# Eight-image chain of linear attention, 3x3 convolutions and routed expert bottleneck

A Trainium2 kernel in raw Bass, and a series of changes to it. Each change is traced through the code, then its result is given.

The kernel pipelines eight images: on each engine but GpSimd, `iteration(f, attn, back)` runs its share of conv2, L1 and routing for image `f`, attention and conv1 for image f + 1, and projection, L3 and output for image f - 1. TensorE writes PSUM banks held in pairs by four `Ring` objects, whose tables name the semaphore count that frees each bank, while ScalarE and VectorE empty them. In conv1, ScalarE writes a `SLOPE`-scaled copy of each 512-token chunk into one of three `y1` buffers, VectorE writes the high part `y1_h` and then takes the maximum in place, and GpSimd or VectorE subtracts the two into `y1_l`. The depthwise convolution is six units and 50 tap steps per image on VectorE (34 for the last image), spread over the places of `steps_at`, with ScalarE doing some first taps and the closing Relu. Semaphores whose counts grow with the image order the engines.

## The inputs

The reference program's inputs, by name, type and shape:

~~~text
x: float32 [8, 64, 64, 48]
L0_conv_w_qkv: float32 [48, 144]
L0_conv_b_qkv: float32 [144]
L0_conv_w_ln: float32 [48, 48]
L0_conv_b_ln: float32 [48]
L0_conv_bn_gamma: float32 [48]
L0_conv_bn_beta: float32 [48]
L0_conv_bn_mean: float32 [48]
L0_conv_bn_var: float32 [48]
L0_conv_w1: float32 [1, 1, 96, 96]
L0_conv_b1: float32 [96]
L0_conv_w2: float32 [3, 3, 96, 96]
L0_conv_b2: float32 [96]
L0_conv_w3: float32 [1, 1, 96, 48]
L0_conv_b3: float32 [48]
L1_conv_dw_kernel: float32 [3, 3, 1, 48]
L1_conv_dw_bias: float32 [48]
L1_conv_pw_kernel: float32 [1, 1, 48, 48]
L1_conv_pw_bias: float32 [48]
L1_conv_gamma: float32 [48]
L1_conv_beta: float32 [48]
L1_conv_moving_mean: float32 [48]
L1_conv_moving_var: float32 [48]
L2_conv_Wr: float32 [48, 4]
L2_conv_br: float32 [4]
L2_conv_Wpw: float32 [4, 48, 192]
L2_conv_bpw: float32 [4, 192]
L2_conv_Wdw: float32 [4, 3, 3, 192]
L2_conv_bdw: float32 [4, 192]
L2_conv_Wpwl: float32 [4, 192, 48]
L2_conv_bpwl: float32 [4, 48]
L2_conv_g1: float32 [192]
L2_conv_b1: float32 [192]
L2_conv_m1: float32 [192]
L2_conv_v1: float32 [192]
L2_conv_g2: float32 [192]
L2_conv_b2: float32 [192]
L2_conv_m2: float32 [192]
L2_conv_v2: float32 [192]
L2_conv_g3: float32 [48]
L2_conv_b3: float32 [48]
L2_conv_m3: float32 [48]
L2_conv_v3: float32 [48]
L3_conv_dw_kernel: float32 [3, 3, 1, 48]
L3_conv_dw_bias: float32 [48]
L3_conv_pw_kernel: float32 [1, 1, 48, 48]
L3_conv_pw_bias: float32 [48]
L3_conv_gamma: float32 [48]
L3_conv_beta: float32 [48]
L3_conv_moving_mean: float32 [48]
L3_conv_moving_var: float32 [48]
~~~

## The kernel

This version passes the check below. Parts that the changes do not touch are left out, as marked.

~~~python
from contextlib import ExitStack
import concourse.bass as bass
from concourse import mybir
F32 = mybir.dt.float32
F32R = mybir.dt.float32r
ALU = mybir.AluOpType
ACT = mybir.ActivationFunctionType
AX = mybir.AxisListType
IMAGES, H, W, C = 8, 64, 64, 48
C2 = 2 * C
TOKENS = H * W
PAIRS = H // 2
HALF = TOKENS // 2
WQ = 4
RUN = W // WQ
EXPERTS = 4
M = 192
M1 = 128
M2 = M - M1
TAPS = 9
WP = W + 2
BANK = 512
CHUNKS = TOKENS // BANK
PCHUNKS = HALF // BANK
ROWS = BANK // W
Q_AT, X_AT, K_AT, TOK = 0, C, 2 * C, 3 * C + 1
SUMS = 2 * C + 1
BN_EPS = 1e-3
SLOPE = 0.2
L0, L1, L3, L2 = 0, 1, 2, 3
Z_VAR, Z_GAMMA, Z_MEAN, Z_BETA, Z_BLN, Z_B3, Z_B2 = range(7)
Z_ROWS = 7
T_VAR, T_GAMMA, T_MEAN, T_BETA = 0, 3, 6, 9
T_DWB1, T_PWB1, T_DWB3, T_PWB3 = 12, 13, 14, 15
T_S1, T_S3, T_BPWL = 16, 28, 40
T_ROWS = 44
U_VAR, U_GAMMA, U_MEAN, U_BETA, U_BPW, U_BDW, U_WDW = 0, 2, 4, 6, 8, 12, 16
U_ROWS = U_WDW + EXPERTS * TAPS
Y_DW, Y_DWB, Y_B1, Y_B3 = 0, 2 * TAPS, 2 * TAPS + 2, 2 * TAPS + 4
Y_ALL = Y_B3 + 1
E_BOTTOM, E_OTHER, E_ALL = M1, M1 + M2, M1 + 3 * M2
BEHIND = 128 - C2
APART = C2 - BEHIND
B_COPIES, WT_COPIES, X2_COPIES = 7, 16, 4
X_LOADS = 3 * WQ
Y1_BUFFERS = 3
class Ring:
    def __init__(self, banks, readers, first_free=False):
        assert len(readers) % 2 == 0
        self.banks, self.readers, self.first_free = banks, readers, first_free
    def bank(self, k):
        return self.banks[k % 2]
# ... lines 53 to 59 left out
class Chain:
    def __init__(self, sem, each):
        self.sem, self.each = sem, each
    def begin(self, engine, image):
        self.engine, self.image, self.k = engine, image, 0
    def __call__(self, instruction):
        instruction.then_inc(self.sem, 1)
        self.k += 1
        self.engine.wait_ge(self.sem, self.image * self.each + self.k)
    def end(self):
        assert self.k == self.each, self.k
def columns(ap, offset, dims):
    return bass.AP(ap.tensor, ap.offset + offset, [list(ap.ap[0])] + [list(d) for d in dims])
def twice(row_ap):
    (rs, rn), (es, en) = row_ap.ap
    return bass.AP(row_ap.tensor, row_ap.offset, [[rs, rn], [0, 2], [es, en]])
def conv_chain_kernel(nc, a, out):
    ctx = ExitStack()
    with ctx:
        def sb(name, shape, dt=F32):
            return ctx.enter_context(nc.sbuf_tensor(name, shape, dt))
        def sem(name):
            return ctx.enter_context(nc.semaphore(name))
        def row(name):
            return a[name].rearrange("(o n) -> o n", o=1)
# ... lines 85 to 141 left out
        def scratch(partitions, width):
            at = scratch_used[0]
            scratch_used[0] += width
            assert scratch_used[0] <= (H + 2) * WP
            return h1a_flat[0:partitions, at:at + width]
        tab0, tab96, tab192 = scratch(Z_ROWS, C2), scratch(T_ROWS, C2), scratch(U_ROWS, M)
        wqkv, wln, w1a, w1b = scratch(C + 1, 3 * C), scratch(C, C), scratch(C, C2), scratch(C2 + 1, C2)
# ... lines 149 to 153 left out
        wt_beside = {n: [ot[0:C2, (2 * k + part) * 3 * C2:(2 * k + part + 1) * 3 * C2].rearrange("p (k o) -> p k o", k=3)
                         for part in range(2)] for k, n in enumerate((L1, L3))}
        w2_f, wt_f = scratch(C2, TAPS * C2), scratch(C2, 6 * C2)
        banks = [ctx.enter_context(nc.psum_tensor(f"bank{n}", [128, BANK], F32)) for n in range(8)]
        norm_loaded = sem("norm_loaded")
        first_loaded, w2_loaded, loaded = sem("first_loaded"), sem("w2_loaded"), sem("loaded")
        wt_placed = sem("wt_placed")
        cleared, masks_ready = sem("cleared"), sem("masks_ready")
        prep_pe, prep_dve, prep_act = (sem(n) for n in ("prep_pe", "prep_dve", "prep_act"))
        x_loaded = sem("x_loaded")
        xt_done, qk_done, g_done, m2_done, xqt_done = (sem(n) for n in ("xt_done", "qk_done", "g_done", "m2_done", "xqt_done"))
        conv1_done, conv2_done, w3_done, l1_done = (sem(n) for n in ("conv1_done", "conv2_done", "w3_done", "l1_done"))
        rw_done, expand_done, project_done, l3_done, outt_done = (sem(n) for n in ("rw_done", "expand_done", "project_done", "l3_done", "outt_done"))
        xcm_ready, squared, q4_ready, root_q, root_k = (sem(n) for n in ("xcm_ready", "squared", "q4_ready", "root_q", "root_k"))
        norm_q, norm_k = sem("norm_q"), sem("norm_k")
        u_ready, q_scaled, k_scaled = sem("u_ready"), sem("q_scaled"), sem("k_scaled")
        gt_ready, w1_ready = sem("gt_ready"), sem("w1_ready")
        xq_ready, y1_slope, y1_max, y1h_ready, y1l_ready, y1l_last = (
            sem(n) for n in ("xq_ready", "y1_slope", "y1_max", "y1h_ready", "y1l_ready", "y1l_last"))
        y2_slope, y2_ready, v_ready, ah1_ready, al1_ready = (sem(n) for n in ("y2_slope", "y2_ready", "v_ready", "ah1_ready", "al1_ready"))
        b_copied = {n: (sem(f"b{n}_first_copied"), sem(f"b{n}_rest_copied")) for n in (L1, L3)}
        x2_ready, x2h_ready, x2l_ready, x2_copied = (sem(n) for n in ("x2_ready", "x2h_ready", "x2l_ready", "x2_copied"))
        mean_ready, rwz_ready, rw_ready = (sem(n) for n in ("mean_ready", "rwz_ready", "rw_ready"))
        tap1_ready = sem("tap1_ready")
        diag_ready, taps_done = sem("diag_ready"), sem("taps_done")
        h1b_ready, h1a_ready, h2_ready = (sem(n) for n in ("h1b_ready", "h1a_ready", "h2_ready"))
        v3_ready, ah3_ready, al3_ready = (sem(n) for n in ("v3_ready", "ah3_ready", "al3_ready"))
        sync_waits = sem("sync_waits")
        outc_ready, ot_ready, stored = sem("outc_ready"), sem("ot_ready"), sem("stored")
        attn_chain, attn2_chain = Chain(sem("attn_chain"), 5), Chain(sem("attn2_chain"), 2)
        weight_chain = Chain(sem("weight_chain"), 11)
        rk_ready, mean_sum, pc_ready = sem("rk_ready"), sem("mean_sum"), sem("pc_ready")
        project_weight_chain = Chain(sem("project_weight_chain"), 4)
        tap_step = sem("tap_step")
        A_XT, A_QK, A_G, A_M2, A_XQ = 0, 4, 12, 13, 14
        ring_a = Ring(banks[0:2], [(xcm_ready, 4, n + 1) for n in range(4)]
                      + [(squared, 16, 2 * n + 2) for n in range(8)]
                      + [(gt_ready, 2, 2), (w1_ready, 1, 1)]
                      + [(xq_ready, CHUNKS, n + 1) for n in range(CHUNKS)])
        B_W3, B_L1, B_RW, B_HALO, B_E = 0, 4, 8, 9, 10
        ring_b = Ring(banks[2:4], [(v_ready, PCHUNKS, n + 1) for n in range(PCHUNKS)]
                      + [(x2_ready, PCHUNKS, n + 1) for n in range(PCHUNKS)]
                      + [(rwz_ready, 1, 1), (h1b_ready, 6, 2)]
                      + [(h1b_ready, 6, n + 3) for n in range(4)] + [(h1a_ready, 8, n + 1) for n in range(8)])
        C_1, C_2 = 0, 8
        ring_c = Ring(banks[4:6], [(y1_max, CHUNKS, n + 1) for n in range(CHUNKS)]
                      + [(y2_ready, CHUNKS, n + 1) for n in range(CHUNKS)])
        D_P, D_L3, D_OUT = 0, 4, 8
        ring_d = Ring(banks[6:8], [(ah3_ready, PCHUNKS, n + 1) for n in range(PCHUNKS)]
                      + [(outc_ready, PCHUNKS, n + 1) for n in range(PCHUNKS)]
                      + [(ot_ready, 4, n + 1) for n in range(4)], first_free=True)
        UNIT_ROWS = 2 * ROWS
        OTHER_UNITS = PAIRS // UNIT_ROWS
        UNITS = OTHER_UNITS + H // UNIT_ROWS
        FIRST_STEPS, PAIR_STEPS = 2 * TAPS, 2 * (TAPS - 1)
        TAP_STEPS = FIRST_STEPS + (UNITS - 2) // 2 * PAIR_STEPS
        BY_CONV1, BY_CONV2, BY_PROJECT = 0, CHUNKS, 2 * CHUNKS
        steps_at = (0,) * CHUNKS + (8, 5, 5, 5, 5, 4, 4, 4) + (2, 1, 3, 4)
        assert sum(steps_at) == TAP_STEPS
        def unit(n):
            if n < OTHER_UNITS:
                r0 = n * UNIT_ROWS
                return h1b, dwb[:, r0:r0 + UNIT_ROWS, :], 1, r0
            r0 = (n - OTHER_UNITS) * UNIT_ROWS
            return h1a, dwa[:, r0:r0 + UNIT_ROWS, :], 0, r0
        def tap_input(n, t):
            src, _, _, r0 = unit(n)
            return src[:, r0 + t // 3:r0 + t // 3 + UNIT_ROWS, t % 3:t % 3 + W]
        def tap_of_step(s):
            if s < FIRST_STEPS:
                return s % 2, s // 2
            pair, rest = divmod(s - FIRST_STEPS, PAIR_STEPS)
            return 2 + 2 * pair + rest % 2, 1 + rest // 2
        def last_step(n):
            return FIRST_STEPS + n // 2 * PAIR_STEPS - 1 + n % 2
        def finished_at(place):
            done = sum(steps_at[:place])
            return [n for n in range(UNITS) if done < last_step(n) <= done + steps_at[place]]
        PE_UNITS = (2, 3)
        PE_CHUNKS = len(PE_UNITS) * UNIT_ROWS * W // BANK
        PE_BANKS = (0, 1, 4, 5)
        tap_diag = tok[:, :, :, :].rearrange("p b i c -> p (b i c)")[:, 0:TAPS * 128]
        loads, first_loads = [], []
        def load(dst, src):
            loads.append((dst, src))
        def both(table, r0, rows, src):
            return table[r0:r0 + rows, :].rearrange("r (a c) -> r a c", a=2), twice(src)
        for r0, name in ((Z_VAR, "bn_var"), (Z_GAMMA, "bn_gamma"), (Z_MEAN, "bn_mean"), (Z_BETA, "bn_beta"),
                         (Z_BLN, "b_ln"), (Z_B3, "b3")):
# ... lines 243 to 250 left out
        NORM_LOADS = 9
# ... lines 252 to 261 left out
        for r0, name in ((T_S1, "L1_conv_dw_kernel"), (T_S3, "L3_conv_dw_kernel")):
            dw = a[name].rearrange("h w o c -> h (w o) c")
            for g, (even, odd) in enumerate(((1, 2), (0, 1), (None, 0), (2, None))):
                for par, kh in enumerate((even, odd)):
                    if kh is not None:
                        load(tab96[r0 + 3 * g:r0 + 3 * g + 3, par * C:(par + 1) * C], dw[kh])
# ... lines 268 to 279 left out
        br_row = row("L2_conv_br")
        load(br[:, :], bass.AP(br_row.tensor, br_row.offset, [[0, 128], [1, EXPERTS]]))
        for r0, name in ((U_VAR, "L2_conv_v1"), (U_VAR + 1, "L2_conv_v2"), (U_GAMMA, "L2_conv_g1"),
                         (U_GAMMA + 1, "L2_conv_g2"), (U_MEAN, "L2_conv_m1"), (U_MEAN + 1, "L2_conv_m2"),
                         (U_BETA, "L2_conv_b1"), (U_BETA + 1, "L2_conv_b2")):
            load(tab192[r0:r0 + 1, :], row(name))
        for r0, rows, src in ((U_BPW, EXPERTS, a["L2_conv_bpw"]), (U_BDW, EXPERTS, a["L2_conv_bdw"]),
                              (U_WDW, EXPERTS * TAPS, a["L2_conv_Wdw"].rearrange("e h w m -> (e h w) m"))):
            load(tab192[r0:r0 + rows, :], src)
        cleared_tiles = [w1b, tab96, w3eo]
        def y1_tokens(k):
            return columns(y1[:, :, :], (k % Y1_BUFFERS) * BANK, [[WQ, PAIRS], [1, WQ], [128, 4]])
        def bank_tokens(bank):
            return columns(bank, 0, [[WQ, PAIRS], [1, WQ], [128, 4]])
        def y1_view(tile, k):
            par, i0 = k // 4, 4 * (k % 4)
            return columns(tile[:, :, :], (1 + par) * WP + 1 + i0, [[2 * WP, PAIRS], [RUN, WQ], [1, 4]])
        def tokens(at, outer=()):
            return columns(tok[:, :, :, :], at, [*outer, [TOK, 2 * RUN], [1, C]])
        def token(par, i, at, n):
            return tok[:, par, i, at:at + n]
        def after(engine, semaphore, value):
            if not isinstance(value, int) or value > 0:
                engine.wait_ge(semaphore, value)
        marks = {}
        H1B_WRITES, H1A_WRITES = 6, 8
        POOL_CHUNKS = CHUNKS - 1
        BEFORE = -1
        expand_beside = {BEFORE: (0, 1), 7: (), 8: (9, 10, 11), **{k: (k + 2,) for k in range(7)}}
        block = ctx.enter_context(nc.Block())
        @block.vector
        def _(dve):
            for n, tile in enumerate(cleared_tiles):
                nc.vector.memset(tile[:], 0.0).then_inc(cleared, 1)
            steps = [0]
# ... lines 315 to 330 left out
            def fold_norm(inv, shift, gamma, mean, beta):
                step(nc.vector.reciprocal(inv, inv))
                step(nc.vector.tensor_tensor(inv, inv, gamma, ALU.mult))
                step(nc.vector.tensor_tensor(shift, inv, mean, ALU.mult))
                step(nc.vector.tensor_tensor(shift, beta, shift, ALU.subtract))
# ... lines 336 to 444 left out
            def norms_end(image):
# ... lines 446 to 449 left out
                q = tokens(Q_AT)
                nc.vector.tensor_tensor(q, q, columns(r[:, :, :], 0, [[1, 2 * RUN], [0, C]]), ALU.mult).then_inc(q_scaled, 1)
                attn2_chain.end()
            def sums_out(image):
                bank = ring_a.bank(A_G)
                dve.wait_ge(g_done, image + 1)
                nc.vector.tensor_copy(gt[:, :], bank[0:SUMS, 0:C]).then_inc(gt_ready, 1)
                nc.vector.tensor_tensor(gm[:, :], bank[0:SUMS, 0:C], gram_mask[:, :], ALU.mult).then_inc(gt_ready, 1)
            def conv1_weights(image):
# ... lines 459 to 464 left out
                nc.vector.tensor_scalar(w1_cur[0:C, :], bank[0:C, 0:C2], rk[:, 0:1], None, ALU.mult).then_inc(w1_ready, 1)
            def depthwise_at(image, place, steps=slice(None)):
                if image is not None:
                    done = sum(steps_at[:place])
                    chosen = range(done, done + steps_at[place])[steps]
                    depthwise(image, chosen.start, chosen.stop)
            def depthwise(image, s0, s1, skipped=0):
                for s in range(s0, s1):
# ... lines 473 to 478 left out
                    if n >= 2 and t == 1:
                        dve.wait_ge(tap1_ready, (UNITS - 2) * image + n - 1 - (len(PE_UNITS) if skipped else 0))
                    if t == 0:
                        nc.vector.tensor_scalar(dst, tap_input(n, 0), weight, dyn[:, Y_DWB + c:Y_DWB + c + 1],
# ... lines 483 to 487 left out
            def halo_out(f):
                bank = ring_b.bank(B_HALO)
                dve.wait_ge(expand_done, 13 * f + 1)
                for n, (half, r) in enumerate(((slice(0, M2), PAIRS + 1), (slice(M2, M1), 0))):
                    nc.vector.tensor_scalar(h1b[half, r, 1:W + 1], bank[half, n * W:(n + 1) * W],
                                            dyn[half, Y_B1 + 1:Y_B1 + 2], 0.0, ALU.add, ALU.max).then_inc(h1b_ready, 1)
            def h1b_rows(f, n):
                par, g = n % 2, n // 2
                r0 = 1 + 2 * ROWS * g + par
                dve.wait_ge(expand_done, 13 * f + n + 2)
                nc.vector.tensor_scalar(h1b[:, r0:r0 + 2 * ROWS - 1:2, 1:W + 1],
                                        ring_b.bank(B_E + n)[:, :].rearrange("p (j w) -> p j w", w=W),
                                        dyn[:, Y_B1 + 1:Y_B1 + 2], 0.0, ALU.add, ALU.max).then_inc(h1b_ready, 1)
            def conv1_out(image, f):
                if image is not None:
                    after(dve, l3_done, PCHUNKS * (image - 1))
                    after(dve, x2_copied, 16 * X2_COPIES * image)
                if f is not None:
                    halo_out(f)
                for k in range(BEFORE, CHUNKS + 1):
                    for n in expand_beside[k] if f is not None else ():
                        if n < 4:
                            h1b_rows(f, n)
                    if k < 1 or image is None:
                        continue
                    depthwise_at(f, BY_CONV1 + k - 1)
                    dve.wait_ge(y1_slope, CHUNKS * image + k)
                    bank, buffer = ring_c.bank(C_1 + k - 1)[0:C2, :], (k - 1) % Y1_BUFFERS
                    nc.vector.tensor_tensor(y1_view(y1_h, k - 1), bank_tokens(bank), y1_tokens(k - 1), ALU.max).then_inc(y1h_ready, 1)
                    dve.wait_ge(y1h_ready, CHUNKS * image + k)
                    nc.vector.tensor_tensor(y1[:, buffer, :], bank, y1[:, buffer, :], ALU.max).then_inc(y1_max, 1)
                if image is not None:
                    dve.wait_ge(y1_max, CHUNKS * image + CHUNKS)
                    dve.wait_ge(y1h_ready, CHUNKS * image + CHUNKS)
                    nc.vector.tensor_tensor(y1_view(y1_l, CHUNKS - 1), y1_tokens(CHUNKS - 1),
                                            y1_view(y1_h, CHUNKS - 1).bitcast(F32), ALU.subtract).then_inc(y1l_last, 1)
            def conv2_out(f, back):
                for k in range(CHUNKS):
                    low = k // 2 - 1 if k >= 3 and k % 2 == 1 else None
                    if low is None:
                        depthwise_at(back, BY_CONV2 + k)
                    else:
                        depthwise_at(back, BY_CONV2 + k, steps=slice(0, 1))
                        l1_low_part(f, low)
                        depthwise_at(back, BY_CONV2 + k, steps=slice(1, None))
                    dve.wait_ge(y2_slope, CHUNKS * f + k + 1)
                    dst = y2[(k // 2) % 2][:, (k % 2) * BANK:(k % 2 + 1) * BANK]
                    nc.vector.scalar_tensor_tensor(out=dst, in0=ring_c.bank(C_2 + k)[0:C2, :],
                                                   scalar=col0[:, Z_B2:Z_B2 + 1], in1=dst,
                                                   op0=ALU.add, op1=ALU.max).then_inc(y2_ready, 1)
                    if k >= 2 and k % 2 == 0:
                        w3_out(f, k // 2 - 1)
            def w3_out(f, m):
                dve.wait_ge(w3_done, PCHUNKS * f + m + 1)
                if m >= 2:
                    dve.wait_ge(ah1_ready, PCHUNKS * f + m - 1)
                x_in = columns(xcm[0:C2, :], m * ROWS * WQ, [[1, ROWS * WQ], [128, RUN]])
                nc.vector.scalar_tensor_tensor(
                    out=v[:, m % 2, :].rearrange("p (a b) -> p a b", b=RUN),
                    in0=ring_b.bank(B_W3 + m)[0:C2, :].rearrange("p (a b) -> p a b", b=RUN),
                    scalar=col0[:, Z_B3:Z_B3 + 1], in1=x_in, op0=ALU.add, op1=ALU.add).then_inc(v_ready, 1)
            def l1_low_part(f, m):
                dve.wait_ge(ah1_ready, PCHUNKS * f + m + 1)
                low_part(a_h[L1], a_l[L1], v, m).then_inc(al1_ready, 1)
            def low_part(hi, lo, src, m):
                rows = slice(m * ROWS + 1, (m + 1) * ROWS + 1)
                return nc.vector.scalar_tensor_tensor(
                    out=lo[:, rows, 1:W + 1], in0=src[:, m % 2, :].rearrange("p (j w) -> p j w", w=W), scalar=0.0,
                    in1=hi[:, rows, 1:W + 1].bitcast(F32), op0=ALU.max, op1=ALU.subtract)
            def l3_low_part(b, m):
                dve.wait_ge(v3_ready, PCHUNKS * b + m + 1)
                dve.wait_ge(ah3_ready, PCHUNKS * b + m + 1)
                low_part(a_h[L3], a_l[L3], v, m).then_inc(al3_ready, 1)
            def x2_low_part(f, m):
                dve.wait_ge(x2h_ready, PCHUNKS * f + m + 1)
                rows = slice(m * ROWS, (m + 1) * ROWS)
                nc.vector.tensor_tensor(x2_l[:, rows, :], y1[:, m % 2, :].rearrange("p (j w) -> p j w", w=W),
                                        x2_h[:, rows, :].bitcast(F32), ALU.subtract).then_inc(x2l_ready, 1)
# ... lines 566 to 571 left out
            def route(f):
                dve.wait_ge(rw_done, f + 1)
                nc.vector.tensor_tensor(rwz[:, :], ring_b.bank(B_RW)[:, 0:EXPERTS], br[:, :], ALU.add).then_inc(rwz_ready, 1)
# ... lines 575 to 579 left out
            def mix_weights(f):
                weight_chain.begin(dve, f)
                dve.wait_ge(rw_ready, f + 1)
                weight_chain(nc.vector.tensor_tensor(prod[:, :, :], lin[:, :, :], columns(rw[:, :], 0, [[0, Y_ALL], [1, EXPERTS]]), ALU.mult))
                weight_chain(nc.vector.tensor_reduce(dyn[:, :], prod[:, :, :], axis=AX.X, op=ALU.add))
                weight_chain(nc.vector.tensor_tensor(dyn[:, :], dyn[:, :], lin_const[:, :], ALU.add))
# ... lines 586 to 591 left out
                weight_chain.end()
                project_weight_chain.begin(dve, f)
                mix(project_weight_chain, pk[:, :, :].rearrange("p c f -> p (c f)"),
                    wpl[:, :, :, :].rearrange("p e c f -> p e (c f)"))
                project_weight_chain.end()
                nc.vector.tensor_copy(pc[:, 0, C:C2], pk[:, 0, :]).then_inc(pc_ready, 1)
                for half in range(2):
                    nc.vector.tensor_scalar(pc[:, 1 + half, C:C2], pk[:, 1, :], mask_half[:, half:half + 1], None, ALU.mult)\
                        .then_inc(pc_ready, 1)
            def iteration(f, attn, back):
                conv2_out(f, back)
                depthwise_at(back, BY_PROJECT)
                w3_out(f, PCHUNKS - 1)
                depthwise_at(back, BY_PROJECT + 1)
                l1_low_part(f, PCHUNKS - 1)
                if back is not None:
                    l3_low_part(back, 0)
                    depthwise_at(back, BY_PROJECT + 2)
                    l3_low_part(back, 1)
                    depthwise_at(back, BY_PROJECT + 3)
                else:
                    prepare_experts()
                x2_low_part(f, 0)
                x2_low_part(f, 1)
                if back is not None:
                    l3_low_part(back, 2)
                    l3_low_part(back, 3)
                x2_low_part(f, 2)
                mean_out(f)
                x2_low_part(f, 3)
                route(f)
                if attn is not None:
                    norms_begin(attn)
                mix_weights(f)
                if attn is not None:
                    norms_end(attn)
                    sums_out(attn)
                    conv1_weights(attn)
                conv1_out(attn, f)
                if attn is None:
                    depthwise(f, 0, FIRST_STEPS)
                    depthwise(f, FIRST_STEPS + PAIR_STEPS, TAP_STEPS, skipped=PAIR_STEPS)
# ... lines 634 to 647 left out
        def wait(sp, semaphore, value):
            if not isinstance(value, int) or value > 0:
                sp.wait_ge(semaphore, value)
                sp.sem_inc(sync_waits, 1)
        def x_rows(image):
            return a["x"][image].rearrange("(j b) (q i) c -> b q j i c", b=2, q=WQ)
        def load_x(sp, image):
            src = x_rows(image)
            wait(sp, xqt_done, CHUNKS * image)
            for n in range(2 * WQ):
                par, q = n % 2, n // 2
                sp.dma_start(tok[q::WQ, par, :, X_AT:X_AT + C], src[par, q]).then_inc(x_loaded, 16)
            for q in range(WQ):
                sp.dma_start(tok[q::WQ, 1, :, Q_AT:Q_AT + C], src[0, q]).then_inc(x_loaded, 16)
        def copy_beside(sp, n, half):
            r0, rows = half * PAIRS // 2, PAIRS // 2
# ... lines 664 to 684 left out
        def store(sp, image):
            wait(sp, ot_ready, 4 * image + 4)
            dst = out[image].rearrange("(j b) (q i) c -> q j b (i c)", b=2, q=WQ)
            for q in range(WQ):
                sp.dma_start(dst[q], ot[q::WQ, :].rearrange("p (b n) -> p b n", b=2)).then_inc(stored, 16)
        def beside_l1(sp, f):
            for half in range(2):
# ... lines 692 to 704 left out
        def _(sp):
# ... lines 706 to 722 left out
            def iteration(f, attn, back):
                if attn is not None:
                    load_x(sp, attn)
                beside_l1(sp, f)
                if back is not None:
                    beside_l3(sp, back, f + 1)
                copy_x2(sp, f)
                if back is not None:
                    store(sp, back)
# ... lines 732 to 736 left out
            store(sp, IMAGES - 1)
            sp.wait_ge(stored, 16 * WQ * IMAGES)
        @block.gpsimd
        def _(pool):
            nc.gpsimd.memset(ident[:, :], 0.0).then_inc(masks_ready, 1)
            nc.gpsimd.memset(gram_mask[:, :], 0.0).then_inc(masks_ready, 1)
            pool.wait_ge(masks_ready, 2)
            nc.gpsimd.affine_select(out=ident[:, :], in_=ident[:, :], compare_op=ALU.not_equal, fill=1.0,
                                    base=0, pattern=[[-1, 128]], channel_multiplier=1).then_inc(masks_ready, 1)
            nc.gpsimd.affine_select(out=gram_mask[:, :], in_=gram_mask[:, :], compare_op=ALU.not_equal, fill=1.0,
                                    base=-C, pattern=[[-1, C]], channel_multiplier=1).then_inc(masks_ready, 1)
            def scale_k(image):
                pool.wait_ge(squared, 16 * image + 16)
                pool.wait_ge(u_ready, image + 1)
                k = tokens(K_AT)
                nc.gpsimd.tensor_tensor(k, k, columns(u[:, :, :], 2 * RUN, [[1, 2 * RUN], [0, C]]), ALU.mult).then_inc(k_scaled, 1)
            def split_y1(image):
                for k in range(POOL_CHUNKS):
                    pool.wait_ge(y1h_ready, CHUNKS * image + k + 1)
                    pool.wait_ge(y1_max, CHUNKS * image + k + 1)
                    nc.gpsimd.tensor_tensor(y1_view(y1_l, k), y1_tokens(k), y1_view(y1_h, k).bitcast(F32),
                                            ALU.subtract).then_inc(y1l_ready, 1)
            scale_k(0)
            split_y1(0)
            with pool.Fori(1, IMAGES) as image:
                scale_k(image)
                split_y1(image)
        @block.tensor
        def _(pe):
            pe.wait_ge(norm_loaded, 16 * NORM_LOADS)
            pe.wait_ge(masks_ready, 4)
            nc.tensor.transpose(banks[0][0:C2, 0:Z_ROWS], tab0[:, :], ident[0:Z_ROWS, 0:Z_ROWS]).then_inc(prep_pe, 1)
# ... lines 769 to 786 left out
            def prepare_biases():
                pe.wait_ge(prep_dve, marks["columns"])
                for n, (layer, t) in enumerate(((L1, T_DWB1), (L3, T_DWB3))):
                    nc.tensor.matmul(banks[7][0:C2, 64 + n:65 + n], pw[layer][0:C, :], col96[0:C, t:t + 1],
                                     start=True, stop=True).then_inc(prep_pe, 1)
# ... lines 792 to 825 left out
            def conv1(image, f):
                for k in range(BEFORE, CHUNKS + 1):
# ... lines 828 to 836 left out
                    if image is not None and k > 0:
                        if k == 1:
                            pe.wait_ge(w1_ready, image + 1)
                        bank = ring_c.take(pe, image, C_1 + k - 1)
                        pe.wait_ge(xq_ready, CHUNKS * image + k)
                        nc.tensor.matmul(bank[0:C2, :], w1_cur[:, :], xq[:, (k - 1) % 2, :], start=True, stop=True)\
                            .then_inc(conv1_done, 1)
                    for n in expand_beside[k] if f is not None else ():
                        expand(f, n)
            def conv2(image):
                for k in range(CHUNKS):
                    bank = ring_c.take(pe, image, C_2 + k)
                    for n, (wgt, src) in enumerate(((w2_h, y1_h), (w2_l, y1_h), (w2_h, y1_l))):
                        if k == 0 and n == 0:
                            pe.wait_ge(y1h_ready, CHUNKS * image + CHUNKS)
                        if k == 0 and n == 2:
                            pe.wait_ge(y1l_ready, POOL_CHUNKS * image + POOL_CHUNKS)
                            pe.wait_ge(y1l_last, image + 1)
                        for t in range(TAPS):
                            rows, cols = slice(k * ROWS + t // 3, k * ROWS + t // 3 + ROWS), slice(t % 3, t % 3 + W)
# ... lines 857 to 882 left out
            def routing(image):
                bank = ring_b.take(pe, image, B_RW)
                pe.wait_ge(mean_ready, image + 1)
                nc.tensor.matmul(bank[:, 0:EXPERTS], mean_b[:, :], wr[:, :], start=True, stop=True).then_inc(rw_done, 1)
            def expand_rows(out_ap, at, par, rows, start, stop):
                src = x2[par][:, rows.start * W:rows.stop * W]
                nc.tensor.matmul(out_ap, ew_h[:, at:at + M1], src, start=start, stop=False)
                return nc.tensor.matmul(out_ap, ew_l[:, at:at + M1], src, start=False, stop=stop)
# ... lines 891 to 943 left out
            def l1(image, chunks):
                pair_conv(image, L1, ring_b, B_L1, l1_done, chunks)
            def l3(image):
                pair_conv(image, L3, ring_d, D_L3, l3_done, range(PCHUNKS))
            def iteration(f, attn, back):
                conv2(f)
                if back is not None:
                    project(back, (0,))
                w3(f, PCHUNKS - 1)
                if back is not None:
                    project(back, (1,))
                else:
                    pe.wait_ge(prep_dve, marks["pairs"])
                    pe.wait_ge(wt_placed, 16 * WT_COPIES)
                    nc.tensor.matmul(banks[7][:, 128:128 + C], ones[0:C, :], norm3[:, :], start=True, stop=True).then_inc(prep_pe, 1)
                    for n in range(2):
                        rows, cols = slice(0, (M1, M2)[n]), slice(n * M1, (M1, M)[n])
                        nc.tensor.matmul(banks[7][0:C2, 192 + cols.start:192 + cols.stop], ones[rows, 0:C2], norm1[rows, cols],
                                         start=True, stop=True).then_inc(prep_pe, 1)
                l1(f, (0, 1))
                if back is not None:
                    project(back, (2, 3))
                if attn is not None:
                    transpose_x(attn, (0, 1))
                l1(f, (2,))
                if attn is not None:
                    transpose_x(attn, (2, 3))
                l1(f, (3,))
                if attn is not None:
                    attention_scores(attn)
                routing(f)
                if back is not None:
                    l3(back)
                if attn is not None:
                    attention_sums(attn)
                if back is not None:
                    out_tokens(back)
                if attn is not None:
                    attention_weights(attn)
                expand_halo(f)
                conv1(attn, f)
# ... lines 985 to 1000 left out
        def _(act):
# ... lines 1002 to 1004 left out
            def x_out(image, chunks):
                for n in chunks:
                    act.wait_ge(xt_done, 4 * image + n + 1)
                    nc.scalar.activation(xcm[0:C2, n * BANK:(n + 1) * BANK], ring_a.bank(A_XT + n)[0:C2, :], ACT.Copy)\
                        .then_inc(xcm_ready, 1)
            def scores_out(image):
                for n in range(8):
                    act.wait_ge(qk_done, 8 * image + n + 1)
                    src = ring_a.bank(A_QK + n)[:, 0:4 * C2].rearrange("p (m b s c) -> p m b s c", m=2, b=2, s=2)
                    for s, at in enumerate((Q_AT, K_AT)):
                        dst = columns(tok[:, :, :, :], 2 * n * TOK + at, [[TOK, 2], [RUN * TOK, 2], [1, C]])
                        nc.scalar.activation(dst, src[:, :, :, s, :], ACT.Square).then_inc(squared, 1)
            def fourth_powers(image):
                act.wait_ge(squared, 16 * image + 16)
                nc.scalar.activation(q4.rearrange("p (n c) -> p n c", c=C), tokens(Q_AT), ACT.Square).then_inc(q4_ready, 1)
            def root_of_q(image):
                act.wait_ge(norm_q, image + 1)
                nc.scalar.activation(s2[:, 0, :], s2[:, 0, :], ACT.Sqrt).then_inc(root_q, 1)
            def root_of_k(image):
                act.wait_ge(norm_k, image + 1)
                nc.scalar.activation(rk[:, :], rk[:, :], ACT.Sqrt, scale=float(TOKENS)).then_inc(root_k, 1)
            def conv1_slope(image, f):
                for k in range(BEFORE, CHUNKS + 1):
                    if image is not None and 0 <= k < CHUNKS:
                        act.wait_ge(xqt_done, CHUNKS * image + k + 1)
                        if k >= 2:
                            act.wait_ge(conv1_done, CHUNKS * image + k - 1)
                        nc.scalar.activation(xq[0:C2, k % 2, :], ring_a.bank(A_XQ + k)[0:C2, :], ACT.Copy).then_inc(xq_ready, 1)
                    if image is not None and k > 0:
                        act.wait_ge(conv1_done, CHUNKS * image + k)
                        if k > Y1_BUFFERS:
                            act.wait_ge(y1l_ready, POOL_CHUNKS * image + k - Y1_BUFFERS)
                        else:
                            after(act, y1l_last, image)
                        nc.scalar.activation(y1[:, (k - 1) % Y1_BUFFERS, :], ring_c.bank(C_1 + k - 1)[0:C2, :], ACT.Copy, scale=SLOPE)\
                            .then_inc(y1_slope, 1)
                    for n in expand_beside[k] if f is not None else ():
                        if n >= 4:
                            h1a_rows(f, n)
            def first_tap(image, n):
                _, dst, c, _ = unit(n)
                if n == PE_UNITS[0]:
                    act.wait_ge(h1a_ready, H1A_WRITES * (image + 1))
                nc.scalar.activation(dst, tap_input(n, 0), ACT.Identity, bias=dyn[:, Y_DWB + c:Y_DWB + c + 1],
                                     scale=dyn[:, Y_DW + c * TAPS:Y_DW + c * TAPS + 1]).then_inc(tap1_ready, 1)
            def finish_unit(image, n, skipped=0):
                _, dst, _, _ = unit(n)
                act.wait_ge(tap_step, TAP_STEPS * image + last_step(n) - skipped)
                nc.scalar.activation(dst, dst, ACT.Relu).then_inc(h2_ready, 1)
            def conv2_slope(f, back):
                if back is not None:
                    first_tap(back, 2)
                    first_tap(back, 3)
                for k in range(CHUNKS):
                    act.wait_ge(conv2_done, CHUNKS * f + k + 1)
                    after(act, w3_done, PCHUNKS * f + k // 2 - 1)
                    nc.scalar.activation(y2[(k // 2) % 2][:, (k % 2) * BANK:(k % 2 + 1) * BANK],
                                         ring_c.bank(C_2 + k)[0:C2, :], ACT.Identity, bias=b2s[:, 0:1], scale=SLOPE)\
                        .then_inc(y2_slope, 1)
                    if back is not None:
                        for n in {2: (4,), 3: (5,)}.get(k, ()):
                            first_tap(back, n)
                        for n in finished_at(BY_CONV2 + k):
                            finish_unit(back, n)
                    if k >= 2 and k % 2 == 0:
                        l1_high_part(f, k // 2 - 1)
            def l1_high_part(f, m):
                act.wait_ge(v_ready, PCHUNKS * f + m + 1)
                high_part(a_h[L1], v, m).then_inc(ah1_ready, 1)
            def high_part(hi, src, m):
                return nc.scalar.activation(hi[:, m * ROWS + 1:(m + 1) * ROWS + 1, 1:W + 1],
                                            src[:, m % 2, :].rearrange("p (j w) -> p j w", w=W), ACT.Relu)
# ... lines 1077 to 1098 left out
            def route(f):
                act.wait_ge(rwz_ready, f + 1)
                nc.scalar.activation(rw[:, :], rwz[:, :], ACT.Sigmoid).then_inc(rw_ready, 1)
            def l3_out(b, chunks):
                for m in chunks:
                    act.wait_ge(l3_done, PCHUNKS * b + m + 1)
                    nc.scalar.activation(outc[:, m * BANK:(m + 1) * BANK], ring_d.bank(D_L3 + m)[0:C2, :], ACT.Identity,
                                         bias=conv_bias[:, 1:2], scale=inv96[:, L3:L3 + 1]).then_inc(outc_ready, 1)
            def tokens_out(b):
                for n in range(4):
                    act.wait_ge(outt_done, 4 * b + n + 1)
                    src = ring_d.bank(D_OUT + n)[:, 0:4 * C2].rearrange("p (i b c) -> p b i c", b=2, c=C)
                    dst = columns(ot, 4 * n * C, [[RUN * C, 2], [C, 4], [1, C]])
                    nc.scalar.activation(dst, src, ACT.Copy).then_inc(ot_ready, 1)
            def h1a_rows(f, n):
                par, g = n % 2, (n - 4) // 2
                r0 = 1 + 2 * ROWS * g + par
                act.wait_ge(expand_done, 13 * f + n + 2)
                nc.scalar.activation(h1a[:, r0:r0 + 2 * ROWS - 1:2, 1:W + 1],
                                     ring_b.bank(B_E + n)[:, :].rearrange("p (j w) -> p j w", w=W), ACT.Relu,
                                     bias=dyn[:, Y_B1:Y_B1 + 1]).then_inc(h1a_ready, 1)
            def iteration(f, attn, back):
                conv2_slope(f, back)
                if back is not None:
                    project_affine(back, f + 1, 0)
                l1_high_part(f, PCHUNKS - 1)
                if back is not None:
                    project_affine(back, f + 1, 1)
                l1_out(f, (0,))
                if back is not None:
                    finish_unit(back, 4)
                    finish_unit(back, 5)
                l1_out(f, (1,))
                if back is not None:
                    project_affine(back, f + 1, 2)
                    project_affine(back, f + 1, 3)
                if attn is not None:
                    x_out(attn, (0, 1))
                l1_out(f, (2,))
                if attn is not None:
                    x_out(attn, (2, 3))
                l1_out(f, (3,))
                if attn is not None:
                    scores_out(attn)
                route(f)
                if attn is not None:
                    fourth_powers(attn)
                if back is not None:
                    l3_out(back, (0, 1))
                if attn is not None:
                    root_of_q(attn)
                if back is not None:
                    l3_out(back, (2, 3))
                    tokens_out(back)
                if attn is not None:
                    root_of_k(attn)
                act.wait_ge(weight_chain.sem, weight_chain.each * (f + 1))
                for t in range(TAPS) if attn is None else ():
                    nc.scalar.activation(tap_diag[:, t * 128:(t + 1) * 128], ident[:, :], ACT.Copy,
                                         scale=dyn[:, Y_DW + t:Y_DW + t + 1]).then_inc(diag_ready, 1)
                conv1_slope(attn, f)
            x_out(0, range(4))
            scores_out(0)
            fourth_powers(0)
            root_of_q(0)
            root_of_k(0)
            conv1_slope(0, None)
            act.wait_ge(prep_dve, marks["variances"])
            nc.scalar.activation(inv96[:, L1:], inv96[:, L1:], ACT.Sqrt).then_inc(prep_act, 1)
            nc.scalar.activation(invm[:, :, :], invm[:, :, :], ACT.Sqrt).then_inc(prep_act, 1)
            act.wait_ge(prep_dve, marks["pairs"])
            iteration(0, 1, None)
            with act.Fori(1, IMAGES - 1) as f:
                iteration(f, f + 1, f - 1)
            iteration(IMAGES - 1, None, IMAGES - 2)
            act.wait_ge(h1a_ready, H1A_WRITES * IMAGES)
            for n in range(OTHER_UNITS + len(PE_UNITS), UNITS):
                first_tap(IMAGES - 1, n)
            for n in range(OTHER_UNITS):
                finish_unit(IMAGES - 1, n)
            for n, b in enumerate(PE_BANKS):
                act.wait_ge(taps_done, n + 1)
                nc.scalar.activation(dwa[:, n * ROWS:(n + 1) * ROWS, :], banks[b][:, :].rearrange("p (j w) -> p j w", w=W),
# ... lines 1182 to 1188 left out
def kernel(**inputs):
# ... lines 1190 to 1195 left out
    for name, value in inputs.items():
        value = _np.ascontiguousarray(value)
        arrays[f"in_{name}_dram"] = value
        args[name] = nc.dram_tensor(f"in_{name}_dram", value.shape, _mybir.dt.from_np(value.dtype), kind="ExternalInput").ap()
    out = nc.dram_tensor("out_dram", (IMAGES, H, W, C), _mybir.dt.float32, kind="ExternalOutput").ap()
# ... lines 1201 to 1203 left out
~~~

## The check

Each version is built for the chip and then run in the instruction-level simulator with its race detector on. The run must end, and the outputs must be finite and agree with the reference within bounds. A version can fail by a data race (a PSUM bank conflict among them), a semaphore race, a deadlock, NaN or inf, wrong values, a read of memory that it has not written, or a refusal by the build. The simulator fills memory that was never written with NaN and refuses most reads of bytes that still belong to an earlier tile.

## Change 1, to the kernel above

This one passes the check and is taken as given; some later changes start from it.

~~~diff
--- before.py
+++ after.py
@@ -601,12 +601,13 @@
             def iteration(f, attn, back):
                 conv2_out(f, back)
                 depthwise_at(back, BY_PROJECT)
+                if back is not None:
+                    l3_low_part(back, 0)
+                depthwise_at(back, BY_PROJECT + 1)
                 w3_out(f, PCHUNKS - 1)
-                depthwise_at(back, BY_PROJECT + 1)
+                depthwise_at(back, BY_PROJECT + 2)
                 l1_low_part(f, PCHUNKS - 1)
                 if back is not None:
-                    l3_low_part(back, 0)
-                    depthwise_at(back, BY_PROJECT + 2)
                     l3_low_part(back, 1)
                     depthwise_at(back, BY_PROJECT + 3)
                 else:
~~~

## Change 2, on top of change 1

~~~diff
--- before.py
+++ after.py
@@ -208,7 +208,7 @@
         FIRST_STEPS, PAIR_STEPS = 2 * TAPS, 2 * (TAPS - 1)
         TAP_STEPS = FIRST_STEPS + (UNITS - 2) // 2 * PAIR_STEPS
         BY_CONV1, BY_CONV2, BY_PROJECT = 0, CHUNKS, 2 * CHUNKS
-        steps_at = (0,) * CHUNKS + (8, 5, 5, 5, 5, 4, 4, 4) + (2, 1, 3, 4)
+        steps_at = (0, 1, 1, 1, 0, 1, 0, 0) + (8, 5, 5, 5, 5, 4, 4, 4) + (1, 1, 1, 3)
         assert sum(steps_at) == TAP_STEPS
         def unit(n):
             if n < OTHER_UNITS:
@@ -514,7 +514,6 @@
                     dve.wait_ge(y1_slope, CHUNKS * image + k)
                     bank, buffer = ring_c.bank(C_1 + k - 1)[0:C2, :], (k - 1) % Y1_BUFFERS
                     nc.vector.tensor_tensor(y1_view(y1_h, k - 1), bank_tokens(bank), y1_tokens(k - 1), ALU.max).then_inc(y1h_ready, 1)
-                    dve.wait_ge(y1h_ready, CHUNKS * image + k)
                     nc.vector.tensor_tensor(y1[:, buffer, :], bank, y1[:, buffer, :], ALU.max).then_inc(y1_max, 1)
                 if image is not None:
                     dve.wait_ge(y1_max, CHUNKS * image + CHUNKS)
~~~

The change moves four depthwise steps into conv1 and drops the vector engine's wait on `y1h_ready` between writing `y1_h` and the in-place maximum on `y1`. Two things are to be checked: whether the first instruction's read of `y1` is ordered before the second's write without that wait, and whether the early taps run only once their `h1b` rows are written and `dwb` is free.

At k = 1 VectorE waits for `y1_slope` and issues the maximum into `y1_view(y1_h, k - 1)`, reading `y1_tokens(0)`. Its offsets 4p + i + 128q, with p < 32, i < 4 and q < 4, cover all 512 elements of buffer 0. The next instruction is `nc.vector.tensor_tensor(y1[:, buffer, :], bank, y1[:, buffer, :], ALU.max)` with `buffer` = 0, which writes the same 512 elements. ScalarE posted `y1_slope` before the first maximum began, so that wait says nothing about its reads. The first maximum posts `y1h_ready`, and VectorE no longer waits for it in between. Nothing the second maximum has observed covers the first one's read of `y1`, so the two race.

The Trainium skill ("VectorE: DVE Perf Modes") measures stale reads after an unsynchronised write on this engine, not harm from a write after a read; here it is the check's rule that is broken.

`iteration(0, 1, None)` handles conv1 of image 1, so image 0's conv1 precedes every trip and has no `f`. `depthwise_at` chooses no step for `None`. The race at image 0's first chunk comes before any early tap.

Verdict: it fails with a data race.

Result: the version failed with a data race.

~~~text
RaceCondition: Single-core race (core 0)
WRITE(y1) without proper synchronization with prior op READ(y1) which is DVE instruction #67, but this WRITE is only synchronized with DVE instructions through #66.
Prior Instruction I-188 : DVE TensorTensor wait:S[y1_slope]>=1 out=[dt.float32r@y1_parts_set+67:[[8712, 96], [132, 32], [16, 4], [1, 4]]] in=[dt.float32@bank4_set:[[512, 96], [1, 128], [128, 4]], dt.float32@y1_set:[[1536, 96], [1, 128], [128, 4]]] op=AluOpType.max  update:S[y1h_ready]++1
Current Instruction I-189 : DVE TensorTensor out=[dt.float32@y1_set:[[1536, 96], [1, 512]]] in=[dt.float32@bank4_set:[[512, 96], [1, 512]], dt.float32@y1_set:[[1536, 96], [1, 512]]] op=AluOpType.max  update:S[y1_max]++1
~~~

## Change 3, on top of change 1

~~~diff
--- before.py
+++ after.py
@@ -208,7 +208,7 @@
         FIRST_STEPS, PAIR_STEPS = 2 * TAPS, 2 * (TAPS - 1)
         TAP_STEPS = FIRST_STEPS + (UNITS - 2) // 2 * PAIR_STEPS
         BY_CONV1, BY_CONV2, BY_PROJECT = 0, CHUNKS, 2 * CHUNKS
-        steps_at = (0,) * CHUNKS + (8, 5, 5, 5, 5, 4, 4, 4) + (2, 1, 3, 4)
+        steps_at = (0, 1, 1, 1, 0, 1, 0, 0) + (8, 5, 5, 5, 5, 4, 4, 4) + (1, 1, 1, 3)
         assert sum(steps_at) == TAP_STEPS
         def unit(n):
             if n < OTHER_UNITS:
~~~

The change moves four depthwise steps into conv1 and shortens the project places, with `l3_low_part(back, 0)` already issued early. Two things are to be checked: whether the early taps read only written `h1b` rows and overwrite `dwb` only after `project` has read it, and whether `first_tap` and `finish_unit` on the scalar engine still meet the shifted steps through `tap1_ready` and `tap_step` without a deadlock.

The four early steps are s = 0 to 3: taps 0 and 1 of units 0 and 1, at k = 2, 3, 4 and 6 of `conv1_out(attn, f)`. They read `h1b` rows 0 to 31. The last writer of those rows, `h1b_rows(f, 3)`, is issued at k = 1, ahead of the maximum whose `y1h_ready` VectorE then waits for in the same trip. That maximum had waited for `y1_slope`, which ScalarE posts behind every `finish_unit(back, n)` and after a conv1 matmul; TensorE issues all of `project(back, ...)` earlier, and its matmuls complete in order. Rows are written and `dwb` has been read.

Steps 18 and 19 now fall at conv2's k = 2 and need `tap1_ready` counts 1 and 2, posted ahead of `conv2_slope`'s loop. Steps 34 and 35 fall at k = 5 and need counts 3 and 4, issued by ScalarE at its k = 2 and k = 3.

`finish_unit` waits for 17 at k = 1, 18 at k = 2, 33 and 34 at k = 5, each after ScalarE posted that k's `y2_slope`. Counts 49 and 50 lie in the last project place, behind `l3_low_part(back, 1)`, and ScalarE issues `project_affine(back, f + 1, 1)` before waiting for them. No circle closes.

Verdict: it passes the check.

Result: the version passed the check.

## Change 4, to the kernel above

~~~diff
--- before.py
+++ after.py
@@ -753,7 +753,6 @@
             def split_y1(image):
                 for k in range(POOL_CHUNKS):
                     pool.wait_ge(y1h_ready, CHUNKS * image + k + 1)
-                    pool.wait_ge(y1_max, CHUNKS * image + k + 1)
                     nc.gpsimd.tensor_tensor(y1_view(y1_l, k), y1_tokens(k), y1_view(y1_h, k).bitcast(F32),
                                             ALU.subtract).then_inc(y1l_ready, 1)
             scale_k(0)
~~~

The change removes the GpSimd wait on `y1_max` in `split_y1`, leaving `y1h_ready` as the only wait before the subtraction into `y1_l`. Two things are to be checked: whether `y1h_ready` at that count implies that the in-place maximum on the `y1` buffer has finished, and whether `y1l_ready` still lets the scalar engine refill a `y1` buffer only after the vector engine is done with it.

In `conv1_out` the maximum that writes `y1_h` posts `y1h_ready`. VectorE then executes `dve.wait_ge(y1h_ready, CHUNKS * image + k)` and only afterwards issues the second maximum, which rewrites `y1[:, buffer, :]` and posts `y1_max`. A chunk's `y1h_ready` is therefore reached before its second maximum has started. The same count releases GpSimd, whose subtraction reads `y1_tokens(k)`, all 512 elements of that buffer.

For chunk 0 of image 0, count 1 lets VectorE's write and GpSimd's read of `y1` go together, with no semaphore between them: a data race. A chip can be harmed too. Until the second maximum lands, `y1` holds the `SLOPE`-scaled copy, so a convolution value of 1.0 gives 0.2 - 1.0 = -0.8 in `y1_l` where a rounding remainder belongs.

The refill at ScalarE's k > 3 puts chunk k - 1 over chunk k - 4 and waits for that chunk's `y1l_ready`, which no longer covers its second maximum. It also waits for `conv1_done`, and `ring_c` frees that matmul's bank by `y1_max` of chunk k - 3, a later maximum. The refill stays ordered; the read in `split_y1` does not.

Verdict: it fails with a data race.

Result: the version failed with a data race.

~~~text
RaceCondition: Single-core race (core 0)
READ(y1) without proper synchronization with prior op WRITE(y1) which is DVE instruction #68, but this READ is only synchronized with DVE instructions through #67.
Prior Instruction I-190 : DVE TensorTensor wait:S[y1h_ready]>=1 out=[dt.float32@y1_set:[[1536, 96], [1, 512]]] in=[dt.float32@bank4_set:[[512, 96], [1, 512]], dt.float32@y1_set:[[1536, 96], [1, 512]]] op=AluOpType.max  update:S[y1_max]++1
Current Instruction I-1722 :  PL TensorTensor wait:S[y1h_ready]>=1 out=[dt.float32r@y1_parts_set+4423:[[8712, 96], [132, 32], [16, 4], [1, 4]]] in=[dt.float32@y1_set:[[1536, 96], [1, 128], [128, 4]], dt.float32@y1_parts_set+67:[[8712, 96], [132, 32], [16, 4], [1, 4]]] op=AluOpType.subtract  update:S[y1l_ready]++1
~~~
